# A change to a kernel

A Trainium2 kernel in raw Bass for eight cores. Each change is traced through the code before it is run; then its result is given, and at the end why.

## The inputs

From the reference program:

~~~python
kernel_name = 'mk_macaron_d1_jaxref_1024_54a90f'
def setup_inputs(seed: int = 0):
    np.random.seed(seed)
    _w = jnp.asarray
    def _L0_attn_setup():
        import jax, jax.numpy as jnp
        import numpy as np
        D_IN = 1024
        D_ATT = 1024
        D_OUT = 1024
        N, S = (8, 4096)
        key = jax.random.key(seed)
        ks = jax.random.split(key, 5)
        sc_in = 1.0 / np.sqrt(D_IN)
        sc_att = 1.0 / np.sqrt(D_ATT)
        return {'x': jax.random.normal(ks[0], (N, S, D_IN), dtype=jnp.float32), 'Wq': jax.random.normal(ks[1], (D_IN, D_ATT), dtype=jnp.float32) * sc_in, 'bq': jnp.zeros((D_ATT,), dtype=jnp.float32), 'Wk': jax.random.normal(ks[2], (D_IN, D_ATT), dtype=jnp.float32) * sc_in, 'bk': jnp.zeros((D_ATT,), dtype=jnp.float32), 'Wv': jax.random.normal(ks[3], (D_IN, D_ATT), dtype=jnp.float32) * sc_in, 'bv': jnp.zeros((D_ATT,), dtype=jnp.float32), 'Wo': jax.random.normal(ks[4], (D_ATT, D_OUT), dtype=jnp.float32) * sc_att, 'bo': jnp.zeros((D_OUT,), dtype=jnp.float32)}
    _L0_attn_in = _L0_attn_setup()
    def _L0_ffn_setup():
        import jax, jax.numpy as jnp
        import numpy as np
        D_MODEL = 1024
        key = jax.random.key(seed)
        k_x, k_w, k_a1, k_a2 = jax.random.split(key, 4)
        x = jax.random.normal(k_x, (4, 2048, D_MODEL), dtype=jnp.float32)
        weight = jax.random.normal(k_w, (D_MODEL, D_MODEL), dtype=jnp.float32) * 0.02
        aux_weight1 = jax.random.normal(k_a1, (D_MODEL, D_MODEL), dtype=jnp.float32) * 0.02
        aux_weight2 = jax.random.normal(k_a2, (D_MODEL, D_MODEL), dtype=jnp.float32) * 0.02
        bias = jnp.zeros((D_MODEL,), dtype=jnp.float32)
        return {'x': x, 'weight': weight, 'aux_weight1': aux_weight1, 'aux_weight2': aux_weight2, 'bias': bias}
    _L0_ffn_in = _L0_ffn_setup()
    _d = {
        "L0_attn_x": _L0_attn_in["x"],
        "L0_attn_Wq": _L0_attn_in["Wq"],
        "L0_attn_bq": _L0_attn_in["bq"],
        "L0_attn_Wk": _L0_attn_in["Wk"],
        "L0_attn_bk": _L0_attn_in["bk"],
        "L0_attn_Wv": _L0_attn_in["Wv"],
        "L0_attn_bv": _L0_attn_in["bv"],
        "L0_attn_Wo": _L0_attn_in["Wo"],
        "L0_attn_bo": _L0_attn_in["bo"],
        "L0_ffn_weight": _L0_ffn_in["weight"],
        "L0_ffn_aux_weight1": _L0_ffn_in["aux_weight1"],
        "L0_ffn_aux_weight2": _L0_ffn_in["aux_weight2"],
        "L0_ffn_bias": _L0_ffn_in["bias"],
    }
    _x0 = _d["L0_attn_x"]
    _d["L0_attn_x"] = jax.random.normal(jax.random.fold_in(jax.random.key(seed), 1), (32, 2048, 1024), dtype=_x0.dtype)
    del _x0
    return _d
~~~

## The kernel

This version passes the check below. Parts that the changes do not touch are left out, as marked.

~~~python
import numpy as np
import concourse.bass as bass
import concourse.mybir as mybir
from concourse.bass_utils import run_bass_kernel_spmd
F32 = mybir.dt.float32
BF16 = mybir.dt.bfloat16
AF = mybir.ActivationFunctionType
ALU = mybir.AluOpType
AX = mybir.AxisListType
NCORES = 8
SEQ_PER_CORE = 4
S_LEN = 2048
D = 1024
TILE = 512
NT = SEQ_PER_CORE * S_LEN // TILE
NB = 4 * NT
TPS = S_LEN // TILE
NCH = D // 128
def build_program():
    nc = bass.Bass("TRN2", target_bir_lowering=False)
    x_d = nc.dram_tensor("x", [SEQ_PER_CORE * S_LEN, D], F32, kind="ExternalInput").ap()
    wt_d = nc.dram_tensor("Wt", [D, D], F32, kind="ExternalInput").ap()
    a1_d = nc.dram_tensor("A1", [D, D], F32, kind="ExternalInput").ap()
    a2_d = nc.dram_tensor("A2", [D, D], F32, kind="ExternalInput").ap()
    wq_d = nc.dram_tensor("Wq", [D, D], F32, kind="ExternalInput").ap()
    wk_d = nc.dram_tensor("Wk", [D, D], F32, kind="ExternalInput").ap()
    wv_d = nc.dram_tensor("Wv", [D, D], F32, kind="ExternalInput").ap()
# ... lines 28 to 34 stand in the diff
    def sb(name, cols, dt=F32):
        return nc.alloc_sbuf_tensor(name, [128, cols], dt).ap()
    Mb = sb("Mb", NCH * D, BF16)
    W1 = sb("W1", NCH * D, BF16)
    W2 = sb("W2", NCH * D, BF16)
    W3 = sb("W3", NCH * D, BF16)
    XR = [sb(f"xr{i}", 4 * D) for i in range(3)]
    BF, BO = sb("BF", D), sb("BO", D)
    Tr = [sb(f"tr{i}", D) for i in range(4)]
    U = [sb(f"u{i}", D, BF16) for i in range(4)]
    UF = [sb(f"uf{i}", D, BF16) for i in range(4)]
# ... lines 46 to 53 stand in the diff
    bvK = sb("bvK", NCH)
    bst = [sb(f"bst{i}", 12) for i in range(2)]
    mv = {n: [sb(f"mv{n}_{i}", 2) for i in range(4)] for n in (1, 2)}
# ... lines 57 to 68 stand in the diff
    s_x = [sem(f"s_x{i}") for i in range(3)]
    s_y1st = [sem(f"s_y1st{i}") for i in range(3)]
    s_u2st = [sem(f"s_u2st{i}") for i in range(2)]
# ... lines 72 to 106 stand in the diff
            s.dma_start(out=XR[k % 3].rearrange("p (sb d) -> p sb d", d=D),
                        in_=x_d[k * TILE:(k + 1) * TILE, :].rearrange("(sb p) d -> p sb d", p=128),
                        ).then_inc(s_x[k % 3], 16)
        for c in range(NCH):
            s.wait_ge(s_w1[0][c], 32)
        load_x(0)
        s.dma_start(out=BF, in_=brow_d["bfn"].partition_broadcast(128)).then_inc(s_bf, 16)
        for c in range(NCH):
            s.wait_ge(s_a2[c], 16)
        load_x(1)
        load_x(2)
        s.dma_start(out=BO, in_=brow_d["bo"].partition_broadcast(128)).then_inc(s_bo, 16)
# ... lines 119 to 125 stand in the diff
                s.wait_ge(a_n2, 4 * (k + 1))
                load_x(k + 3)
        def load_y1(k):
            s.dma_start(out=XR[yslot(k)], in_=y1sp[k]).then_inc(s_y1ld[yslot(k)], 16)
        def load_u2(k):
            s.dma_start(out=U2F[k % 2], in_=u2sp[k]).then_inc(s_u2ld[k % 2], 16)
        for i in range(3):
            s.wait_ge(s_y1st[i], 16 * ((NT + 2 - i) // 3))
        for i in range(2):
            s.wait_ge(s_u2st[i], 16 * (NT // 2))
        s.wait_ge(a_n2, NB)
        load_y1(0)
        load_y1(1)
        s.wait_ge(p_v, 8 * (NT - 1))
        load_u2(0)
        s.wait_ge(p_v, 8 * NT)
        load_u2(1)
        for k in range(NT + 1):
            if k + 2 < NT:
                s.wait_ge(p_q, 8 * (k + 1))
                load_u2(k + 2)
            if k >= 1:
                for sb_ in range(4):
                    b = 4 * (k - 1) + sb_
                    s.wait_ge(v_out, b + 1)
                    s.dma_start(out=out_d[128 * b:128 * b + 128, :],
                                in_=XR[yslot(k - 1)][:, D * sb_: D * sb_ + D]).then_inc(s_out[yslot(k - 1)], 16)
            if k + 2 < NT:
# ... lines 154 to 156 left out
        for i in range(3):
            s.wait_ge(s_out[yslot(i)], 64 * ((NT + 2 - i) // 3))
    def gpsimd_program(g):
        def load_chunk(dst, src, c, done, lo=0, hi=D):
            g.dma_start(out=dst[:, D * c + lo: D * c + hi], in_=src[128 * c: 128 * c + 128, lo:hi]).then_inc(done, 16)
        def load(dst, src, done):
            g.dma_start(out=dst.rearrange("p (c d) -> p c d", d=D),
                        in_=src.rearrange("(c p) d -> p c d", p=128)).then_inc(done, 16)
        for c in range(NCH):
            load_chunk(W2, a1_d, c, s_w1[0][c])
            load_chunk(W1, wt_d, c, s_w1[0][c], 0, 512)
        for c in range(NCH):
            load_chunk(W1, wt_d, c, s_w1[1][c], 512, D)
# ... lines 170 to 172 left out
        def rstd_ln1(b):
            r = rs[1][b % 4]
            g.wait_ge(v_s1, b + 1)
            if b >= 4:
                g.wait_ge(v_n1, b - 3)
            g.tensor_tensor(out=r[:, 1:2], in0=r[:, 0:1], in1=c_mhalf, op=ALU.pow).then_inc(g_r1, 1)
        def rstd_ln2(b):
            r = rs[2][b % 4]
            g.wait_ge(v_s2, b + 1)
            if b >= 4:
                g.wait_ge(a_n2, b - 3)
            g.tensor_tensor(out=r[:, 1:2], in0=r[:, 0:1], in1=c_mhalf, op=ALU.pow).then_inc(g_r2, 1)
        def rstd_act(b, ready, freed, done):
            m, r = mv[2][b % 4], rs[2][b % 4]
            g.wait_ge(ready, b + 1)
            if b >= 4:
                g.wait_ge(freed, b - 3)
            g.tensor_scalar(out=r[:, 0:1], in0=m[:, 1:2], scalar1=1e-5, scalar2=None, op0=ALU.add)
            g.drain()
            g.tensor_tensor(out=r[:, 1:2], in0=r[:, 0:1], in1=c_mhalf, op=ALU.pow)
            g.drain()
            g.tensor_scalar(out=r[:, 2:3], in0=m[:, 0:1], scalar1=r[:, 1:2], scalar2=-1.0,
                            op0=ALU.mult, op1=ALU.mult).then_inc(done, 1)
        g.wait_ge(p_pt, 16)
        load(W1, wk_d, s_wk)
        load(W2, wv_d, s_wv)
        for b in range(8):
# ... lines 200 to 212 stand in the diff
            g.tensor_scalar(out=r[:, 0:1], in0=m[:, 1:2], scalar1=1e-5, scalar2=None, op0=ALU.add)
            g.tensor_scalar(out=r[:, 2:3], in0=m[:, 0:1], scalar1=-1.0, scalar2=None, op0=ALU.mult)
            g.drain()
# ... lines 216 to 226 stand in the diff
        for h in range(2):
            for c in range(NCH):
                t.wait_ge(s_w1[h][c], 32 if h == 0 else 16)
                for m in range(NCH):
                    if h == 1 and c == 0:
                        if m % 2 == 0:
# ... lines 233 to 245 stand in the diff
            t.wait_ge(s_a2[c], 16)
            for m in range(4):
                if c == 0:
# ... lines 249 to 255 stand in the diff
            for h in range(2):
                for c in range(NCH):
                    ins = t.matmul(out=pair[:, 512 * h: 512 * h + 512], lhsT=lhs[:, lcols(c): lcols(c) + 128],
                                   rhs=rhs[:, D * c + 512 * h: D * c + 512 * h + 512],
                                   start=(c == 0), stop=(c == NCH - 1))
            return ins
        def chunk_matmul(bank, w, c, fm):
            for d in range(NCH):
# ... lines 264 to 279 stand in the diff
                        t.wait_ge(v_m, 4)
                    if b == 0 and h == 0:
                        t.wait_ge(a_m, max(c + 1, 5))
                    ins = t.matmul(out=F1PAIR(b)[:, 512 * h: 512 * h + 512],
                                   lhsT=UF[b % 4][:, 128 * c: 128 * c + 128],
# ... lines 285 to 330 stand in the diff
                t.wait_ge(s_wk, 16)
# ... lines 332 to 344 stand in the diff
        t.wait_ge(s_wq, 16)
        def q_chunk(k, c):
# ... lines 347 to 479 stand in the diff
            a.activation(out=Tr[b % 4], in_=Tr[b % 4], func=AF.Tanh).then_inc(a_th1, 1)
# ... lines 481 to 501 stand in the diff
            if n >= 4:
                a.wait_ge(v_kv, n - 3)
# ... lines 504 to 523 stand in the diff
            a.wait_ge(p_q, n + 1)
            if n >= 4:
                a.wait_ge(v_V, n - 3)
            else:
                a.wait_ge(v_kv, 8 * NT)
            a.activation(out=ER[n % 4], in_=qbank(k, c), func=AF.Exp, bias=bcol["bq"][:, c:c + 1], scale=1.0)
            a.activation(out=RR[n % 4], in_=qbank(k, c), func=AF.Relu, bias=bcol["bq"][:, c:c + 1],
                         scale=1.0).then_inc(a_q, 1)
        def den_ln(k, c):
            n = 8 * k + c
            i = NCH * (k // TPS) + c
            a.wait_ge(v_qf, n + 1)
            a.activation(out=RR[n % 4], in_=ER[n % 4], func=AF.Ln, bias=c_eps6,
                         scale=Ksum[:, i:i + 1]).then_inc(a_ln, 1)
        def den_inv(k, c):
            n = 8 * k + c
            a.wait_ge(a_ln, n + 1)
            a.activation(out=RR[n % 4], in_=RR[n % 4], func=AF.Exp, scale=-1.0).then_inc(a_w, 1)
        def gelu(k, q):
            b = 4 * k + q
            a.wait_ge(v_bo, b + 1)
            a.activation(out=Tr[b % 4], in_=Tr[b % 4], func=AF.Gelu_apprx_tanh).then_inc(a_g, 1)
        def tanh2(k, q):
# ... lines 547 to 588 stand in the diff
        v.memset(c_mhalf, -0.5)
        v.memset(c_eps6, 1e-6).then_inc(v_const, 1)
# ... lines 591 to 598 stand in the diff
            v.drain()
            return v.bn_aggr(out=m, in_=w)
        def xrows(b):
            return XR[(b // 4) % 3][:, D * (b % 4): D * (b % 4) + D]
        def yrows(b):
            return XR[yslot(b // 4)][:, D * (b % 4): D * (b % 4) + D]
        def stats1(b):
            if b % 4 == 0:
                v.wait_ge(s_x[(b // 4) % 3], 16 * (b // 12 + 1))
            v.wait_ge(v_s1, b)
            moments(xrows(b), bst[0], mv[1][b % 4])
            v.drain()
            v.tensor_scalar(out=rs[1][b % 4][:, 0:1], in0=mv[1][b % 4][:, 1:2], scalar1=1e-5, scalar2=None,
                            op0=ALU.add).then_inc(v_s1, 1)
# ... lines 613 to 621 stand in the diff
            v.wait_ge(p_f1, b + 1)
            v.tensor_tensor(out=Tr[b % 4], in0=F1PAIR(b), in1=BF, op=ALU.add).then_inc(v_b1, 1)
        def resid1(b):
            v.wait_ge(a_th1, b + 1)
            v.scalar_tensor_tensor(out=xrows(b), in0=Tr[b % 4], scalar=0.5, in1=xrows(b),
                                   op0=ALU.mult, op1=ALU.add).then_inc(v_y1, 1)
        def stats2(b):
            if b >= 4:
                v.wait_ge(a_n2, b - 3)
            v.wait_ge(v_y1, b + 1)
            v.wait_ge(v_s2, b)
            moments(xrows(b), bst[1], mv[2][b % 4])
            v.drain()
            v.tensor_scalar(out=rs[2][b % 4][:, 2:3], in0=mv[2][b % 4][:, 0:1], scalar1=-1.0, scalar2=None, op0=ALU.mult)
            v.tensor_scalar(out=rs[2][b % 4][:, 0:1], in0=mv[2][b % 4][:, 1:2], scalar1=1e-5, scalar2=None,
                            op0=ALU.add).then_inc(v_s2, 1)
        def k_feature(k, c):
            n = 8 * k + c
            v.wait_ge(a_kr, n + 1)
            v.scalar_tensor_tensor(out=ER[n % 4], in0=ER[n % 4], scalar=1.0, in1=RR[n % 4],
                                   op0=ALU.min, op1=ALU.add, accum_out=KsumP[:, n:n + 1])
            v.drain()
        def kv_product(k, c):
            n = 8 * k + c
            v.wait_ge(p_v, n + 1)
            v.scalar_tensor_tensor(out=RR[n % 4], in0=vbank(c), scalar=1.0, in1=ER[n % 4],
                                   op0=ALU.mult, op1=ALU.mult, accum_out=KVP[:, n:n + 1]).then_inc(v_kv, 1)
        def sequence_sums(i):
            w = NCH * TPS
            Ks, KVs = Ksum[:, NCH * i: NCH * i + NCH], KV[:, NCH * i: NCH * i + NCH]
            v.drain()
            v.tensor_reduce(out=Ks, in_=KsumP[:, w * i: w * i + w].rearrange("p (t c) -> p c t", c=NCH),
                            axis=AX.X, op=ALU.add)
            v.tensor_reduce(out=KVs, in_=KVP[:, w * i: w * i + w].rearrange("p (t c) -> p c t", c=NCH),
                            axis=AX.X, op=ALU.add)
            v.drain()
            v.tensor_tensor(out=bvK, in0=bcol["bv"], in1=Ks, op=ALU.mult)
            v.drain()
            v.tensor_tensor(out=KVs, in0=KVs, in1=bvK, op=ALU.add).then_inc(v_sum, 1)
        for b in range(4):
            stats1(b)
        for b in range(4):
# ... lines 664 to 670 stand in the diff
        norm1(5)
        v.wait_ge(s_bf, 16)
        v.wait_ge(s_bcol, 48)
        bias1(0)
        for b in range(5):
            bias1(b + 1)
            resid1(b)
            stats2(b)
            if b == 3:
                norm1(6)
        norm1(7)
        stats1(8)
        resid1(5)
        stats2(5)
        for j in range(NB):
            k, q = j // 4, j % 4
            if j + 8 < NB:
                norm1(j + 8)
            if j + 6 < NB:
                bias1(j + 6)
            if j + 9 < NB:
                stats1(j + 9)
            if j + 6 < NB:
# ... lines 694 to 696 left out
            if j + 6 < NB:
                stats2(j + 6)
            k_feature(k, 2 * q + 1)
            kv_product(k, 2 * q + 1)
            if j % 16 == 15:
                sequence_sums(j // 16)
        v.wait_ge(v_sum, SEQ_PER_CORE)
        v.wait_ge(s_bo, 16)
        def q_feature(k, c):
            n = 8 * k + c
            v.wait_ge(a_q, n + 1)
            v.scalar_tensor_tensor(out=ER[n % 4], in0=ER[n % 4], scalar=1.0, in1=RR[n % 4],
                                   op0=ALU.min, op1=ALU.add).then_inc(v_qf, 1)
        def attend(k, c):
            n = 8 * k + c
            i = NCH * (k // TPS) + c
# ... lines 713 to 725 stand in the diff
            v.tensor_tensor(out=Tr[b % 4], in0=OPAIR[q], in1=BO, op=ALU.add).then_inc(v_bo, 1)
        def resid2(k, q):
            b = 4 * k + q
            if q == 0:
                v.wait_ge(s_y1ld[yslot(k)], 16 * (k // 3 + 1))
            v.wait_ge(a_g, b + 1)
            v.tensor_tensor(out=yrows(b), in0=yrows(b), in1=Tr[b % 4], op=ALU.add).then_inc(v_y2, 1)
        def stats3(b):
            if b >= 4:
                v.wait_ge(g_n3, b - 3)
            v.wait_ge(v_y2, b + 1)
            v.wait_ge(v_s3, b)
            moments(yrows(b), bst[b % 2], mv[2][b % 4]).then_inc(v_s3, 1)
# ... lines 739 to 745 stand in the diff
            v.scalar_tensor_tensor(out=yrows(b), in0=Tf[b % 4], scalar=0.5, in1=yrows(b),
# ... lines 747 to 780 stand in the diff
                bias_f(k - 1, 2)
                bias_f(k - 1, 3)
# ... lines 783 to 813 stand in the diff
        block.gpsimd(gpsimd_program)
        block.tensor(tensor_program)
        block.scalar(scalar_program)
        block.vector(vector_program)
    return nc
# ... lines 819 to 825 stand in the diff
    Wv = np.ascontiguousarray(np.asarray(L0_attn_Wv, np.float32))
    Wo = np.ascontiguousarray(np.asarray(L0_attn_Wo, np.float32))
    W = np.asarray(L0_ffn_weight, np.float32)
    A1 = np.ascontiguousarray(np.asarray(L0_ffn_aux_weight1, np.float32))
    A2 = np.ascontiguousarray(np.asarray(L0_ffn_aux_weight2, np.float32))
    Wt = np.ascontiguousarray(W.T)
    def bias_fm(b):
# ... lines 833 to 839 stand in the diff
        xs = x[ci * SEQ_PER_CORE:(ci + 1) * SEQ_PER_CORE].reshape(SEQ_PER_CORE * S_LEN, D)
        in_maps.append({
            "x": np.ascontiguousarray(xs),
            "Wt": Wt, "A1": A1, "A2": A2,
# ... lines 844 to 850 stand in the diff
                          for r in res.results], axis=0)
    return out
~~~

## The check

Each version is built for the chip and then run in the instruction-level simulator with its race detector on. The run must end, and the outputs must be finite and agree with the reference within bounds. A version can fail by a data race, a semaphore race, a deadlock, NaN or inf, wrong values, a read of memory that it has not written, or a refusal by the build. The simulator fills memory that was never written with NaN and refuses most reads of bytes that still belong to an earlier tile.

## Change 1, to the kernel above

~~~diff
--- before.py
+++ after.py
@@ -28,7 +28,6 @@
     wo_d = nc.dram_tensor("Wo", [D, D], F32, kind="ExternalInput").ap()
     bcol_d = {n: nc.dram_tensor(n, [128, NCH], F32, kind="ExternalInput").ap() for n in ("bq", "bk", "bv")}
     brow_d = {n: nc.dram_tensor(n, [D], F32, kind="ExternalInput").ap() for n in ("bo", "bfn")}
-    ibf_d = nc.dram_tensor("Ibf", [128, 128], BF16, kind="ExternalInput").ap()
     out_d = nc.dram_tensor("out", [SEQ_PER_CORE * S_LEN, D], F32, kind="ExternalOutput").ap()
     y1sp = nc.dram_tensor("y1sp", [NT, 128, 4 * D], F32, kind="Internal").ap()
     u2sp = nc.dram_tensor("u2sp", [NT, 128, 4 * D], BF16, kind="Internal").ap()
@@ -46,8 +45,7 @@
     U2F = [sb(f"u2f{i}", 4 * D, BF16) for i in range(2)]
     ER = [sb(f"er{i}", TILE) for i in range(4)]
     RR = [sb(f"rr{i}", TILE) for i in range(4)]
-    Vb = [sb(f"vb{i}", 4 * D, BF16) for i in range(2)]
-    ibf = sb("ibf", 128, BF16)
+    W4 = sb("W4", NCH * D, BF16)
     bcol = {n: sb(n + "_s", NCH) for n in ("bq", "bk", "bv")}
     KsumP, KVP = sb("KsumP", NCH * NT), sb("KVP", NCH * NT)
     Ksum, KV = sb("Ksum", NCH * SEQ_PER_CORE), sb("KV", NCH * SEQ_PER_CORE)
@@ -57,12 +55,12 @@
     rs = {n: [sb(f"rs{n}_{i}", 3) for i in range(4)] for n in (1, 2)}
     nb = [sb(f"nb{i}", 1) for i in range(4)]
     c_mhalf, c_eps6 = sb("c_mhalf", 1), sb("c_eps6", 1)
+    Ab = [W1[:, 4 * D * i: 4 * D * i + 4 * D] for i in range(2)]
     Tf = [W2.bitcast(F32)[:, D * i: D * i + D] for i in range(4)]
-    PP = [nc.alloc_psum_tensor(f"pp{i}", [128, D], F32).ap() for i in range(3)]
-    psT = [nc.alloc_psum_tensor(f"psT{i}", [128, D], BF16).ap() for i in range(2)]
-    PB = [PP[i // 2][:, 512 * (i % 2): 512 * (i % 2) + 512] for i in range(6)] + [p.bitcast(F32) for p in psT]
+    PP = [nc.alloc_psum_tensor(f"pp{i}", [128, D], F32).ap() for i in range(4)]
+    HB = [PP[i // 2][:, 512 * (i % 2): 512 * (i % 2) + 512] for i in range(8)]
     sem = nc.alloc_semaphore
-    s_ibf, s_bcol, s_bf, s_bo = sem("s_ibf"), sem("s_bcol"), sem("s_bf"), sem("s_bo")
+    s_bcol, s_bf, s_bo = sem("s_bcol"), sem("s_bf"), sem("s_bo")
     s_w1 = [[sem(f"s_w1_{h}_{c}") for c in range(NCH)] for h in range(2)]
     s_a2 = [sem(f"s_a2_{c}") for c in range(NCH)]
     s_wk, s_wv, s_wq, s_wo = sem("s_wk"), sem("s_wv"), sem("s_wq"), sem("s_wo")
@@ -72,35 +70,36 @@
     s_y1ld = [sem(f"s_y1ld{i}") for i in range(3)]
     s_u2ld = [sem(f"s_u2ld{i}") for i in range(2)]
     s_out = [sem(f"s_out{i}") for i in range(3)]
-    p_pt, p_m, p_t1, p_f1, p_t2, p_k, p_v = (sem(n) for n in ("p_pt", "p_m", "p_t1", "p_f1", "p_t2", "p_k", "p_v"))
-    p_q, p_t3, p_o, p_f2 = (sem(n) for n in ("p_q", "p_t3", "p_o", "p_f2"))
+    s_u1t = [sem(f"s_u1t{i}") for i in range(4)]
+    s_u2t = [sem(f"s_u2t{i}") for i in range(4)]
+    s_u3t = [sem(f"s_u3t{i}") for i in range(4)]
+    p_pt, p_m, p_f1, p_k, p_v = (sem(n) for n in ("p_pt", "p_m", "p_f1", "p_k", "p_v"))
+    p_q, p_o, p_f2 = (sem(n) for n in ("p_q", "p_o", "p_f2"))
     a_nb = sem("a_nb")
-    a_pt, a_m, a_t1, a_th1, a_n2, a_t2, a_kr = (sem(n) for n in ("a_pt", "a_m", "a_t1", "a_th1", "a_n2", "a_t2", "a_kr"))
+    a_pt, a_m, a_th1, a_n2, a_kr = (sem(n) for n in ("a_pt", "a_m", "a_th1", "a_n2", "a_kr"))
     a_q, a_ln, a_w, a_g, a_th2 = (sem(n) for n in ("a_q", "a_ln", "a_w", "a_g", "a_th2"))
     v_pt, v_m = sem("v_pt"), sem("v_m")
     v_const, v_s1, v_n1, v_b1, v_y1, v_s2, v_kv, v_sum = (
         sem(n) for n in ("v_const", "v_s1", "v_n1", "v_b1", "v_y1", "v_s2", "v_kv", "v_sum"))
-    v_qf, v_V, v_t3, v_bo, v_y2, v_s3, v_bf, v_out = (
-        sem(n) for n in ("v_qf", "v_V", "v_t3", "v_bo", "v_y2", "v_s3", "v_bf", "v_out"))
+    v_qf, v_V, v_bo, v_y2, v_s3, v_bf, v_out = (
+        sem(n) for n in ("v_qf", "v_V", "v_bo", "v_y2", "v_s3", "v_bf", "v_out"))
     g_r1, g_r2, g_n3 = sem("g_r1"), sem("g_r2"), sem("g_n3")
     def yslot(k):
         return (k + 1) % 3
-    HB = [PP[i // 2][:, 512 * (i % 2): 512 * (i % 2) + 512] for i in range(6)]
-    QHALF = (5, 1, 0, 4, 2, 0, 1, 0)
-    OPAIR = [PP[1], PP[2], PP[1], PP[0]]
-    FPAIR = [PP[2], PP[1], PP[2], PP[0]]
+    OPAIR = [PP[3], PP[2], PP[1], PP[3]]
     def qbank(k, c):
-        return HB[c % 6] if k == 0 else HB[QHALF[c]]
+        return HB[(0, 1, 6, 7, 2, 3, 4, 5)[c] if k == 0 else (1, 4, 6, 2, 4, 7, 1, 6)[c]]
+    def fpair(k, q):
+        return PP[(0, 1, 1, 0)[q] if k + 1 < NT else q]
     def U1BUF(b):
         return U[b] if b < 4 else U[b % 2]
     def F1PAIR(b):
-        return PP[b % 3] if b < 7 else PP[0]
+        return PP[b % 4] if b < 7 else PP[3 * (b % 2)]
     def kbank(c):
         return PP[1 + c % 2][:, 0:512]
     def vbank(c):
         return PP[1 + c % 2][:, 512:1024]
     def sync_program(s):
-        s.dma_start(out=ibf, in_=ibf_d).then_inc(s_ibf, 16)
         for n in ("bq", "bk", "bv"):
             s.dma_start(out=bcol[n], in_=bcol_d[n]).then_inc(s_bcol, 16)
         def load_x(k):
@@ -119,7 +118,8 @@
         for k in range(NT):
             s.wait_ge(v_y1, 4 * (k + 1))
             s.dma_start(out=y1sp[k], in_=XR[k % 3]).then_inc(s_y1st[k % 3], 16)
-            s.wait_ge(a_t2, 4 * (k + 1))
+            for q in range(4):
+                s.wait_ge(s_u2t[q], 16 * (k + 1))
             s.dma_start(out=u2sp[k], in_=U2F[k % 2]).then_inc(s_u2st[k % 2], 16)
             if k + 3 < NT:
                 s.wait_ge(s_y1st[k % 3], 16 * (k // 3 + 1))
@@ -200,13 +200,12 @@
             rstd_ln1(b)
         g.wait_ge(p_m, 8)
         load(W3, wq_d, s_wq)
+        load(W4, wo_d, s_wo)
         for j in range(-6, NB):
             if 8 <= j + 9 < NB:
                 rstd_ln1(j + 9)
             if 0 <= j + 6 < NB:
                 rstd_ln2(j + 6)
-        g.wait_ge(p_k, 8 * NT)
-        load(W1, wo_d, s_wo)
         def norm3(b):
             m, r = mv[2][b % 4], rs[2][b % 4]
             g.wait_ge(v_s3, b + 1)
@@ -216,11 +215,13 @@
             g.tensor_tensor(out=r[:, 1:2], in0=r[:, 0:1], in1=c_mhalf, op=ALU.pow)
             g.drain()
             if b >= 4:
-                g.wait_ge(p_t3, b - 3)
+                g.wait_ge(s_u3t[b % 4], 16 * (b // 4))
             g.tensor_scalar(out=U[b % 4], in0=XR[yslot(b // 4)][:, D * (b % 4): D * (b % 4) + D], scalar1=r[:, 2:3],
                             scalar2=r[:, 1:2], op0=ALU.add, op1=ALU.mult).then_inc(g_n3, 1)
         g.wait_ge(a_n2, NB)
-        g.wait_ge(p_t2, NB)
+        for q in range(4):
+            g.wait_ge(s_u1t[q], 16 * (NB // 4))
+            g.wait_ge(s_u2t[q], 16 * (NB // 4))
         for b in range(NB):
             norm3(b)
     def tensor_program(t):
@@ -233,13 +234,13 @@
                             t.wait_ge(a_pt, m // 2 + 1)
                         else:
                             t.wait_ge(v_pt, m // 2 + 1)
-                    ins = t.matmul(out=PB[m], lhsT=W2[:, D * c + 128 * m: D * c + 128 * m + 128],
+                    ins = t.matmul(out=HB[m], lhsT=W2[:, D * c + 128 * m: D * c + 128 * m + 128],
                                    rhs=W1[:, D * c + 512 * h: D * c + 512 * h + 512],
                                    start=(c == 0), stop=(c == NCH - 1))
                     if c == NCH - 1:
                         ins.then_inc(p_pt, 1)
         def m_matmul(m, h, c, bank):
-            return t.matmul(out=bank, lhsT=Vb[c // 4][:, D * (c % 4) + 128 * m: D * (c % 4) + 128 * m + 128],
+            return t.matmul(out=bank, lhsT=W4[:, D * c + 128 * m: D * c + 128 * m + 128],
                             rhs=W3[:, D * c + 512 * h: D * c + 512 * h + 512],
                             start=(c == 0), stop=(c == NCH - 1))
         for c in range(NCH):
@@ -249,7 +250,7 @@
                     t.wait_ge(a_pt, 5 + m)
                     t.wait_ge(v_pt, 5 + m)
                 for h in range(2):
-                    ins = m_matmul(m, h, c, PB[2 * m + h])
+                    ins = m_matmul(m, h, c, HB[2 * m + h])
                 if c == NCH - 1:
                     ins.then_inc(p_m, 1)
         def block_matmul(pair, lhs, lcols, rhs):
@@ -264,16 +265,12 @@
                 ins = t.matmul(out=bank, lhsT=w[:, D * d + 128 * c: D * d + 128 * c + 128],
                                rhs=fm[:, TILE * d: TILE * d + TILE], start=(d == 0), stop=(d == NCH - 1))
             return ins
-        def block_transpose(bank, u):
-            for c in range(NCH):
-                ins = t.transpose(out=bank[:, 128 * c: 128 * c + 128], in_=u[:, 128 * c: 128 * c + 128], identity=ibf)
-            return ins
         def ffn1(b):
-            if b >= 7:
-                t.wait_ge(v_b1, b)
-            elif b >= 3:
-                t.wait_ge(v_b1, b - 2)
-            t.wait_ge(a_t1, b + 1)
+            if b >= 9:
+                t.wait_ge(v_b1, b - 1)
+            elif b >= 4:
+                t.wait_ge(v_b1, b - 3)
+            t.wait_ge(s_u1t[b % 4], 16 * (b // 4 + 1))
             for h in range(2):
                 for c in range(NCH):
                     if b == 0 and h == 0 and c == 0:
@@ -285,46 +282,28 @@
                                    rhs=Mb[:, D * c + 512 * h: D * c + 512 * h + 512],
                                    start=(c == 0), stop=(c == NCH - 1))
             ins.then_inc(p_f1, 1)
-        def u1_transpose(b):
-            t.wait_ge(v_n1, b + 1)
-            if b >= 1:
-                t.wait_ge(a_t1, b)
-            block_transpose(psT[0], U1BUF(b)).then_inc(p_t1, 1)
-        def u2_transpose(b):
-            t.wait_ge(a_n2, b + 1)
-            if b >= 1:
-                t.wait_ge(a_t2, b)
-            block_transpose(psT[1], U[2 + b % 2]).then_inc(p_t2, 1)
         def k_chunk(k, c):
             if c == 0:
-                t.wait_ge(a_t2, 4 * k + 4)
+                for q in range(4):
+                    t.wait_ge(s_u2t[q], 16 * (k + 1))
             n = 8 * k + c
             if n >= 2:
                 t.wait_ge(a_kr, n - 1)
             else:
-                t.wait_ge(v_b1, 5 + n)
+                t.wait_ge(v_b1, 6 + n)
             chunk_matmul(kbank(c), W1, c, U2F[k % 2]).then_inc(p_k, 1)
         def v_chunk(k, c):
             n = 8 * k + c
             if n >= 2:
                 t.wait_ge(v_kv, n - 1)
             chunk_matmul(vbank(c), W2, c, U2F[k % 2]).then_inc(p_v, 1)
-        t.wait_ge(s_ibf, 16)
         for m in range(4, NCH):
-            bank = (0, 1, 2, 1)[m - 4]
-            if m == 7:
-                t.wait_ge(a_m, 6)
-            else:
-                t.wait_ge(a_m, m - 3)
-                t.wait_ge(v_m, m - 3)
+            t.wait_ge(a_m, m - 3)
+            t.wait_ge(v_m, m - 3)
             for h in range(2):
                 for c in range(NCH):
-                    ins = m_matmul(m, h, c, PP[bank][:, 512 * h: 512 * h + 512])
+                    ins = m_matmul(m, h, c, PP[m - 4][:, 512 * h: 512 * h + 512])
             ins.then_inc(p_m, 1)
-            if m == 4:
-                t.wait_ge(a_m, 4)
-                t.wait_ge(v_m, 4)
-            u1_transpose(m - 4)
         for j in range(-6, NB):
             k, q = j // 4, j % 4
             if j == 0:
@@ -332,13 +311,9 @@
                 t.wait_ge(s_wv, 16)
             if 0 <= j + 6 < NB:
                 ffn1(j + 6)
-            if 4 <= j + 7 < NB:
-                u1_transpose(j + 7)
             if j >= 0:
                 k_chunk(k, 2 * q)
                 v_chunk(k, 2 * q)
-            if 0 <= j + 4 < NB:
-                u2_transpose(j + 4)
             if j >= 0:
                 k_chunk(k, 2 * q + 1)
                 v_chunk(k, 2 * q + 1)
@@ -347,133 +322,117 @@
             if c == 0:
                 t.wait_ge(s_u2ld[k % 2], 16 * (k // 2 + 1))
             if k >= 1:
-                if c in (0, 3):
+                if c == 0:
+                    if k == 1:
+                        t.wait_ge(a_q, 2)
+                    else:
+                        t.wait_ge(v_bf, 4 * (k - 1))
+                elif c == 1:
                     t.wait_ge(v_bo, 4 * (k - 1) + 2)
-                elif c in (1, 2):
+                elif c in (2, 5):
                     t.wait_ge(v_bo, 4 * k)
+                elif c == 3:
+                    t.wait_ge(v_bo, 4 * (k - 1) + 3)
                 elif c == 4:
-                    t.wait_ge(v_bo, 4 * (k - 1) + 3)
-                elif c == 5:
+                    t.wait_ge(a_q, 8 * k + 2)
+                elif c == 6:
+                    t.wait_ge(v_bf, 4 * (k - 1) + 1)
+                else:
                     t.wait_ge(a_q, 8 * k + 3)
-                elif c == 6:
-                    t.wait_ge(a_q, 8 * k + 2)
-                else:
-                    t.wait_ge(a_q, 8 * k + 6)
-            elif c < 2:
+            elif c < 4:
                 t.wait_ge(v_b1, NB)
-            elif c == 2:
+            elif c == 4:
                 t.wait_ge(a_kr, 8 * NT - 1)
-            elif c == 3:
+            elif c == 5:
                 t.wait_ge(v_kv, 8 * NT - 1)
-            elif c == 4:
+            elif c == 6:
                 t.wait_ge(a_kr, 8 * NT)
-            elif c == 5:
+            else:
                 t.wait_ge(v_kv, 8 * NT)
-            else:
-                t.wait_ge(a_q, c - 5)
             chunk_matmul(qbank(k, c), W3, c, U2F[k % 2]).then_inc(p_q, 1)
-        def u3_transpose(b):
-            t.wait_ge(g_n3, b + 1)
-            if b >= 2:
-                t.wait_ge(v_t3, b - 1)
-            block_transpose(psT[b % 2], U[b % 4]).then_inc(p_t3, 1)
         def o_block(k, q):
             if q == 0:
                 if k == 0:
                     t.wait_ge(s_wo, 16)
-                    t.wait_ge(a_q, 4)
-                else:
-                    t.wait_ge(v_bf, 4 * (k - 1) + 2)
+                t.wait_ge(a_q, 8 * k + (4 if k == 0 else 8))
             elif q == 1:
+                t.wait_ge(a_q, 8 * k + (8 if k == 0 else 5))
+                if k >= 1:
+                    t.wait_ge(v_bo, 4 * (k - 1) + 2)
+            elif q == 2:
                 if k == 0:
                     t.wait_ge(a_q, 6)
                 else:
                     t.wait_ge(v_bf, 4 * (k - 1) + 3)
-            elif q == 2:
+            else:
                 t.wait_ge(v_bo, 4 * k + 1)
-            else:
-                if k == 0:
-                    t.wait_ge(a_q, 8)
-                else:
-                    t.wait_ge(v_bf, 4 * k)
             for h in range(2):
                 for c in range(NCH):
                     if q == 0 and h == 0:
                         t.wait_ge(v_V, 8 * k + c + 1)
                     ins = t.matmul(out=OPAIR[q][:, 512 * h: 512 * h + 512],
-                                   lhsT=Vb[k % 2][:, TILE * c + 128 * q: TILE * c + 128 * q + 128],
-                                   rhs=W1[:, D * c + 512 * h: D * c + 512 * h + 512],
+                                   lhsT=Ab[k % 2][:, TILE * c + 128 * q: TILE * c + 128 * q + 128],
+                                   rhs=W4[:, D * c + 512 * h: D * c + 512 * h + 512],
                                    start=(c == 0), stop=(c == NCH - 1))
             ins.then_inc(p_o, 1)
         def ffn2(k, q):
             b = 4 * k + q
             if q == 0:
+                if k >= 1:
+                    t.wait_ge(v_bf, 4 * k)
                 if k + 1 < NT:
-                    t.wait_ge(a_q, 8 * (k + 1) + 4)
-                else:
-                    t.wait_ge(v_bo, 4 * k + 2)
+                    t.wait_ge(a_q, 8 * (k + 1) + 1)
+            elif k + 1 == NT:
+                t.wait_ge(v_bo, 4 * k + (3, 2, 4)[q - 1])
             elif q == 1:
-                if k + 1 < NT:
-                    t.wait_ge(a_q, 8 * (k + 1) + 5)
-                else:
-                    t.wait_ge(v_bo, 4 * k + 3)
+                t.wait_ge(a_q, 8 * (k + 1) + 4)
             elif q == 2:
-                t.wait_ge(v_bf, b - 1)
+                t.wait_ge(v_bf, b)
             else:
-                if k + 1 < NT:
-                    t.wait_ge(a_q, 8 * (k + 1) + 8)
-                else:
-                    t.wait_ge(v_bo, 4 * k + 4)
-            t.wait_ge(v_t3, b + 1)
-            block_matmul(FPAIR[q], UF[b % 4], lambda c: 128 * c, Mb).then_inc(p_f2, 1)
+                t.wait_ge(a_q, 8 * (k + 1) + 7)
+            t.wait_ge(s_u3t[q], 16 * (k + 1))
+            block_matmul(fpair(k, q), UF[b % 4], lambda c: 128 * c, Mb).then_inc(p_f2, 1)
         for k in range(NT):
             q_chunk(k, 0)
             q_chunk(k, 1)
             q_chunk(k, 2)
             if k >= 1:
-                u3_transpose(4 * (k - 1) + 0)
+                ffn2(k - 1, 0)
             q_chunk(k, 3)
             q_chunk(k, 4)
             q_chunk(k, 5)
-            if k >= 1:
-                ffn2(k - 1, 0)
-                u3_transpose(4 * (k - 1) + 1)
             q_chunk(k, 6)
             if k >= 1:
-                u3_transpose(4 * (k - 1) + 2)
                 ffn2(k - 1, 1)
             q_chunk(k, 7)
             if k >= 1:
-                u3_transpose(4 * (k - 1) + 3)
                 ffn2(k - 1, 2)
                 ffn2(k - 1, 3)
             o_block(k, 0)
             o_block(k, 1)
             o_block(k, 2)
             o_block(k, 3)
-        u3_transpose(NB - 4)
-        for q in range(1, 4):
-            u3_transpose(NB - 4 + q)
-            ffn2(NT - 1, q - 1)
-        ffn2(NT - 1, 3)
+        for q in range(4):
+            ffn2(NT - 1, q)
     def scalar_program(a):
         for h in range(2):
             for m in range(0, NCH, 2):
                 a.wait_ge(p_pt, 8 * h + m + 1)
-                a.activation(out=Vb[m // 4][:, D * (m % 4) + 512 * h: D * (m % 4) + 512 * h + 512], in_=PB[m],
+                a.activation(out=W4[:, D * m + 512 * h: D * m + 512 * h + 512], in_=HB[m],
                              func=AF.Copy).then_inc(a_pt, 1)
-        def u1_out(b):
-            a.wait_ge(p_t1, b + 1)
+        def u1_turn(b):
+            a.wait_ge(v_n1, b + 1)
             if b >= 4:
                 a.wait_ge(p_f1, b - 3)
-            a.activation(out=UF[b % 4], in_=psT[0], func=AF.Copy).then_inc(a_t1, 1)
+            a.dma_start(out=UF[b % 4].rearrange("p (c t) -> p c t", t=128), in_=U1BUF(b),
+                        transpose=True).then_inc(s_u1t[b % 4], 16)
         for m in range(4):
             a.wait_ge(p_m, m + 1)
-            a.activation(out=Mb[:, D * m: D * m + 512], in_=PB[2 * m], func=AF.Copy).then_inc(a_m, 1)
+            a.activation(out=Mb[:, D * m: D * m + 512], in_=HB[2 * m], func=AF.Copy).then_inc(a_m, 1)
         for m in range(4, NCH):
             a.wait_ge(p_m, m + 1)
-            a.activation(out=Mb[:, D * m: D * m + D], in_=PP[(0, 1, 2, 1)[m - 4]], func=AF.Copy).then_inc(a_m, 1)
-            u1_out(m - 4)
+            a.activation(out=Mb[:, D * m: D * m + D], in_=PP[m - 4], func=AF.Copy).then_inc(a_m, 1)
+            u1_turn(m - 4)
         a.wait_ge(s_bcol, 48)
         def tanh1(b):
             a.wait_ge(v_b1, b + 1)
@@ -481,21 +440,23 @@
         def norm2(b):
             a.wait_ge(g_r2, b + 1)
             if b >= 2:
-                a.wait_ge(p_t2, b - 1)
+                a.wait_ge(s_u2t[(b - 2) % 4], 16 * ((b - 2) // 4 + 1))
+            else:
+                a.wait_ge(s_u1t[2 + b], 16)
             a.activation(out=nb[b % 4], in_=rs[2][b % 4][:, 2:3], func=AF.Copy,
                          scale=rs[2][b % 4][:, 1:2]).then_inc(a_nb, 1)
             a.wait_ge(a_nb, b + 1)
             a.activation(out=U[2 + b % 2], in_=XR[(b // 4) % 3][:, D * (b % 4): D * (b % 4) + D], func=AF.Identity,
                          bias=nb[b % 4], scale=rs[2][b % 4][:, 1:2]).then_inc(a_n2, 1)
-        def u2_out(b):
+        def u2_turn(b):
             k = b // 4
-            a.wait_ge(p_t2, b + 1)
+            a.wait_ge(a_n2, b + 1)
             if k >= 2 and b % 4 == 0:
                 a.wait_ge(p_v, 8 * (k - 1))
                 a.wait_ge(s_u2st[k % 2], 16 * (k // 2))
             fm = U2F[k % 2].rearrange("p (c t) -> p c t", t=TILE)
-            a.activation(out=fm[:, :, 128 * (b % 4): 128 * (b % 4) + 128],
-                         in_=psT[1].rearrange("p (c t) -> p c t", t=128), func=AF.Copy).then_inc(a_t2, 1)
+            a.dma_start(out=fm[:, :, 128 * (b % 4): 128 * (b % 4) + 128], in_=U[2 + b % 2],
+                        transpose=True).then_inc(s_u2t[b % 4], 16)
         def k_out(k, c):
             n = 8 * k + c
             a.wait_ge(p_k, n + 1)
@@ -504,20 +465,22 @@
             a.activation(out=ER[n % 4], in_=kbank(c), func=AF.Exp, bias=bcol["bk"][:, c:c + 1], scale=1.0)
             a.activation(out=RR[n % 4], in_=kbank(c), func=AF.Relu, bias=bcol["bk"][:, c:c + 1],
                          scale=1.0).then_inc(a_kr, 1)
+        u1_turn(4)
+        u1_turn(5)
         for j in range(-7, NB):
             k, q = j // 4, j % 4
             if 0 <= j + 6 < NB:
                 tanh1(j + 6)
             if j >= 0:
                 k_out(k, 2 * q)
-            if 4 <= j + 7 < NB:
-                u1_out(j + 7)
+            if 6 <= j + 8 < NB:
+                u1_turn(j + 8)
             if 0 <= j + 5 < NB:
                 norm2(j + 5)
-            if 0 <= j + 4 < NB:
-                u2_out(j + 4)
             if j >= 0:
                 k_out(k, 2 * q + 1)
+            if 0 <= j + 5 < NB:
+                u2_turn(j + 5)
         a.wait_ge(v_sum, SEQ_PER_CORE)
         def q_out(k, c):
             n = 8 * k + c
@@ -547,42 +510,57 @@
             b = 4 * k + q
             a.wait_ge(v_bf, b + 1)
             a.activation(out=Tf[q], in_=Tf[q], func=AF.Tanh).then_inc(a_th2, 1)
+        def u3_turn(b):
+            a.wait_ge(g_n3, b + 1)
+            a.wait_ge(p_f1, NB)
+            if b >= 4:
+                a.wait_ge(p_f2, b - 3)
+            a.dma_start(out=UF[b % 4].rearrange("p (c t) -> p c t", t=128), in_=U[b % 4],
+                        transpose=True).then_inc(s_u3t[b % 4], 16)
         for k in range(NT):
             q_out(k, 0)
             q_out(k, 1)
+            den_ln(k, 0)
             q_out(k, 2)
+            den_inv(k, 0)
+            den_ln(k, 1)
+            if k >= 1:
+                u3_turn(4 * (k - 1) + 1)
+            den_inv(k, 1)
             q_out(k, 3)
-            den_ln(k, 0)
-            den_ln(k, 1)
-            den_inv(k, 0)
-            den_inv(k, 1)
+            q_out(k, 4)
             den_ln(k, 2)
-            q_out(k, 4)
+            if k >= 1:
+                u3_turn(4 * (k - 1) + 2)
+            den_ln(k, 3)
             den_inv(k, 2)
-            den_ln(k, 3)
             q_out(k, 5)
+            den_ln(k, 4)
             den_inv(k, 3)
+            if k >= 1:
+                u3_turn(4 * (k - 1) + 3)
             q_out(k, 6)
-            den_ln(k, 4)
+            den_inv(k, 4)
             den_ln(k, 5)
-            den_inv(k, 4)
             q_out(k, 7)
+            den_inv(k, 5)
             den_ln(k, 6)
-            den_inv(k, 5)
             den_ln(k, 7)
             den_inv(k, 6)
             den_inv(k, 7)
             if k >= 1:
                 tanh2(k - 1, 0)
+            gelu(k, 0)
+            if k >= 1:
                 tanh2(k - 1, 1)
-            gelu(k, 0)
-            if k >= 1:
                 tanh2(k - 1, 2)
+                tanh2(k - 1, 3)
             gelu(k, 1)
-            if k >= 1:
-                tanh2(k - 1, 3)
             gelu(k, 2)
+            u3_turn(4 * k + 0)
             gelu(k, 3)
+        for q in range(1, 4):
+            u3_turn(4 * (NT - 1) + q)
         for q in range(4):
             tanh2(NT - 1, q)
     def vector_program(v):
@@ -591,8 +569,8 @@
         for h in range(2):
             for m in range(1, NCH, 2):
                 v.wait_ge(p_pt, 8 * h + m + 1)
-                v.tensor_copy(out=Vb[m // 4][:, D * (m % 4) + 512 * h: D * (m % 4) + 512 * h + 512],
-                              in_=PB[m]).then_inc(v_pt, 1)
+                v.tensor_copy(out=W4[:, D * m + 512 * h: D * m + 512 * h + 512],
+                              in_=HB[m]).then_inc(v_pt, 1)
         def moments(rows, w, m):
             v.bn_stats(out=w[:, 0:6], in_=rows[:, 0:512])
             v.bn_stats(out=w[:, 6:12], in_=rows[:, 512:1024])
@@ -613,9 +591,9 @@
         def norm1(b):
             v.wait_ge(g_r1, b + 1)
             if b >= 6:
-                v.wait_ge(p_t1, b - 1)
+                v.wait_ge(s_u1t[(b - 2) % 4], 16 * ((b - 2) // 4 + 1))
             elif b >= 4:
-                v.wait_ge(p_t1, b - 3)
+                v.wait_ge(s_u1t[b - 4], 16)
             v.tensor_scalar(out=U1BUF(b), in0=xrows(b), scalar1=mv[1][b % 4][:, 0:1], scalar2=rs[1][b % 4][:, 1:2],
                             op0=ALU.subtract, op1=ALU.mult).then_inc(v_n1, 1)
         def bias1(b):
@@ -664,7 +642,7 @@
             norm1(b)
         for m in range(4):
             v.wait_ge(p_m, m + 1)
-            v.tensor_copy(out=Mb[:, D * m + 512: D * m + D], in_=PB[2 * m + 1]).then_inc(v_m, 1)
+            v.tensor_copy(out=Mb[:, D * m + 512: D * m + D], in_=HB[2 * m + 1]).then_inc(v_m, 1)
         for b in range(4, 8):
             stats1(b)
         norm1(4)
@@ -713,13 +691,8 @@
             v.wait_ge(a_w, n + 1)
             if k >= 2 and c == 0:
                 v.wait_ge(p_o, 4 * (k - 1))
-            v.scalar_tensor_tensor(out=Vb[k % 2][:, TILE * c: TILE * c + TILE], in0=ER[n % 4], scalar=KV[:, i:i + 1],
+            v.scalar_tensor_tensor(out=Ab[k % 2][:, TILE * c: TILE * c + TILE], in0=ER[n % 4], scalar=KV[:, i:i + 1],
                                    in1=RR[n % 4], op0=ALU.mult, op1=ALU.mult).then_inc(v_V, 1)
-        def u3_out(b):
-            v.wait_ge(p_t3, b + 1)
-            if b >= 4:
-                v.wait_ge(p_f2, b - 3)
-            v.tensor_copy(out=UF[b % 4], in_=psT[b % 2]).then_inc(v_t3, 1)
         def bias_o(k, q):
             b = 4 * k + q
             v.wait_ge(p_o, b + 1)
@@ -739,7 +712,9 @@
         def bias_f(k, q):
             b = 4 * k + q
             v.wait_ge(p_f2, b + 1)
-            v.tensor_tensor(out=Tf[q], in0=FPAIR[q], in1=BF, op=ALU.add).then_inc(v_bf, 1)
+            if k >= 1:
+                v.wait_ge(v_out, b - 3)
+            v.tensor_tensor(out=Tf[q], in0=fpair(k, q), in1=BF, op=ALU.add).then_inc(v_bf, 1)
         def resid3(b):
             v.wait_ge(a_th2, b + 1)
             v.wait_ge(g_n3, b + 1)
@@ -747,34 +722,34 @@
                                    op0=ALU.mult, op1=ALU.add).then_inc(v_out, 1)
         for k in range(NT):
             q_feature(k, 0)
+            if k >= 1:
+                stats3(4 * (k - 1) + 2)
             q_feature(k, 1)
+            if k >= 1:
+                resid2(k - 1, 3)
+                bias_f(k - 1, 0)
+            attend(k, 0)
             q_feature(k, 2)
             if k >= 1:
                 stats3(4 * (k - 1) + 3)
-            attend(k, 0)
+            q_feature(k, 3)
             attend(k, 1)
-            q_feature(k, 3)
-            if k >= 1:
-                u3_out(4 * (k - 1) + 1)
+            if k >= 2:
+                resid3(4 * (k - 2) + 1)
             q_feature(k, 4)
             attend(k, 2)
-            if k >= 1:
-                u3_out(4 * (k - 1) + 2)
-                bias_f(k - 1, 0)
+            q_feature(k, 5)
+            if k >= 1:
+                bias_f(k - 1, 1)
             attend(k, 3)
-            q_feature(k, 5)
             if k >= 2:
                 resid3(4 * (k - 2) + 2)
             q_feature(k, 6)
-            if k >= 2:
-                resid3(4 * (k - 2) + 3)
-            if k >= 1:
-                u3_out(4 * (k - 1) + 3)
             attend(k, 4)
             q_feature(k, 7)
             attend(k, 5)
-            if k >= 1:
-                bias_f(k - 1, 1)
+            if k >= 2:
+                resid3(4 * (k - 2) + 3)
             attend(k, 6)
             attend(k, 7)
             if k >= 1:
@@ -783,31 +758,24 @@
             bias_o(k, 0)
             if k >= 1:
                 resid3(4 * (k - 1) + 0)
-                resid3(4 * (k - 1) + 1)
             resid2(k, 0)
+            stats3(4 * k + 0)
             bias_o(k, 1)
-            stats3(4 * k + 0)
             bias_o(k, 2)
+            bias_o(k, 3)
             resid2(k, 1)
-            bias_o(k, 3)
             resid2(k, 2)
             stats3(4 * k + 1)
-            stats3(4 * k + 2)
-            resid2(k, 3)
-            u3_out(4 * k + 0)
+        stats3(NB - 2)
+        resid2(NT - 1, 3)
+        stats3(NB - 1)
+        resid3(NB - 7)
         resid3(NB - 6)
         resid3(NB - 5)
-        stats3(NB - 1)
-        u3_out(NB - 3)
-        bias_f(NT - 1, 0)
-        u3_out(NB - 2)
-        u3_out(NB - 1)
-        bias_f(NT - 1, 1)
-        resid3(NB - 4)
-        bias_f(NT - 1, 2)
-        resid3(NB - 3)
-        bias_f(NT - 1, 3)
-        resid3(NB - 2)
+        for q in range(4):
+            bias_f(NT - 1, q)
+            if q >= 1:
+                resid3(NB - 5 + q)
         resid3(NB - 1)
     with nc.Block() as block:
         block.sync(sync_program)
@@ -819,7 +787,6 @@
 def kernel(L0_attn_x, L0_attn_Wq, L0_attn_bq, L0_attn_Wk, L0_attn_bk,
            L0_attn_Wv, L0_attn_bv, L0_attn_Wo, L0_attn_bo,
            L0_ffn_weight, L0_ffn_aux_weight1, L0_ffn_aux_weight2, L0_ffn_bias):
-    import ml_dtypes
     x = np.ascontiguousarray(np.asarray(L0_attn_x, dtype=np.float32))
     Wq = np.ascontiguousarray(np.asarray(L0_attn_Wq, np.float32))
     Wk = np.ascontiguousarray(np.asarray(L0_attn_Wk, np.float32))
@@ -833,7 +800,6 @@
         return np.ascontiguousarray(np.asarray(b, np.float32).reshape(NCH, 128).T)
     def bias_row(b):
         return np.ascontiguousarray(np.asarray(b, np.float32))
-    identbf = np.eye(128, dtype=np.float32).astype(ml_dtypes.bfloat16)
     nc = build_program()
     in_maps = []
     for ci in range(NCORES):
@@ -844,7 +810,6 @@
             "Wq": Wq, "Wk": Wk, "Wv": Wv, "Wo": Wo,
             "bq": bias_fm(L0_attn_bq), "bk": bias_fm(L0_attn_bk), "bv": bias_fm(L0_attn_bv),
             "bo": bias_row(L0_attn_bo), "bfn": bias_row(L0_ffn_bias),
-            "Ibf": identbf,
         })
     res = run_bass_kernel_spmd(nc, in_maps, core_ids=list(range(NCORES)))
     out = np.concatenate([r["out"].reshape(SEQ_PER_CORE, S_LEN, D)
~~~

### Trace

1. The hunks in order.
- Inputs: `Ibf` goes.
- SBUF: `Vb` and `ibf` go; `W4` (8192 bf16 columns) comes; `Ab` becomes two 4096-column views of `W1`.
- PSUM: `PP` grows from 3 to 4 pairs, `psT` goes, and `HB` covers 8 banks.
- Semaphores: `s_u1t`, `s_u2t`, `s_u3t` (four each) replace `p_t*`, `a_t*`, `v_t3`.
- Bank maps: `qbank`, `OPAIR`, `fpair`, `F1PAIR`.
- Sync: the u2 store waits on `s_u2t`.
- GpSimd: `Wo` goes early into `W4`; `norm3` waits on `s_u3t`.
- Tensor: PE transposes removed, waits rewritten.
- Scalar: `u1_turn`, `u2_turn`, `u3_turn` issue DMA transposes; order changed.
- Vector: `u3_out` gone, `bias_f` waits on `v_out`, order changed.
- Host: the identity is dropped.

2. Space and names. `Vb` was 2*4096*2 = 16 KiB per partition, `W4` is 16 KiB, and `ibf` leaves, so SBUF does not grow. Four `[128,1024]` fp32 pairs fill exactly 8 banks. About 100 semaphores are below the 256 on the core, of which some are reserved. Every printed use of `PB`, `Vb`, `psT` and `QHALF` is rewritten.

3. Weight product. Copies for `h` fill `W4[D*m+512*h]` (Scalar even m, Vector odd m). `m_matmul` for m<4 reads only columns 0..511 of each chunk, the h=0 half, after `a_pt >= 5` and `v_pt >= 5`. For m>=4 it reads the h=1 half, after the earlier waits reached 5+3 = 8. `PP[m-4]` waits for `a_m, m-3` and `v_m, m-3`, both drains of that pair. `load(W4, wo_d, s_wo)` follows `p_m >= 8`, which counts the last reader of `W4`. Closed.

4. Transpose legality. The operands are bf16, source and destination are SBUF, the partition dim is 128, and the issuer is Scalar. The Trainium skill's DMA page restricts the plain transpose to HWDGE, 2-byte types and SBUF destinations; all hold. It warns that two transposing streams corrupt each other; all three turns are on the Scalar queue, hence one stream. The output view is `[p, c, t]` with `UF[:,128*c+t]`, and `ffn1` takes `UF[:,128*c:...]` as feature chunk c. Right values need transposed row 128*c+p at (p,c); the Trainium skill does not say how a 3-D output is walked. That stays a small residual doubt.

5. `U` and `UF` in phase 1. `u1_turn(b)` waits `v_n1 >= b+1` and `p_f1 >= b-3`, so `UF[b%4]` is free and the previous transfer on `s_u1t[b%4]` was consumed. `norm1(4)` reuses U[0] after `s_u1t[0] >= 16`; `norm1(6)` after `s_u1t[0] >= 32` (b=4); `norm1(7)` after `s_u1t[1] >= 32` (b=5). `norm2(0)` and `norm2(1)` take U[2] and U[3] after `s_u1t[2]`, `s_u1t[3]`; from b=2, `s_u2t[(b-2)%4]`. So each semaphore has one transfer in flight, and the skill's shared-semaphore hazard does not arise.

6. `U2F`. `u2_turn(8)` needs `p_v >= 8` and `s_u2st[0] >= 16`: tile 0's readers and store are done. `k_chunk(k,0)` and the store wait on all four `s_u2t` at 16*(k+1).

7. Phase 1 banks. ffn1(4) to (7) reuse PP0..PP3 after `v_b1 >= 1..4`. ffn1(8), PP0, waits 5; ffn1(9), PP3, waits 8, its prior user being 7. K/V take PP1 and PP2: n=0 waits `v_b1 >= 6` (b=5, PP1), n=1 waits 7 (b=6, PP2). ffn1(0) waits `a_m` up to 8, freeing all `PP`.

8. Deadlock in phase 1? Scalar at j=-2 does tanh1(4), u1_turn(6), norm2(3), u2_turn(3); j=-1 does tanh1(5), u1_turn(7). `norm1(6)` comes on Vector after stats2(3), needing tanh1(3) from j=-3. `norm1(7)` follows stats2(4), needing tanh1(4). At j=0, ffn1(6) needs u1_turn(6); bias1(6) feeds tanh1(6); k_chunk(0,0) needs u2_turn(3). In a middle trip, u2_turn(4k'), at j=4k'-5, waits for the V chunks of tile k'-2; its last `k_out` precedes it on Scalar. x loads follow `a_n2 >= 4(k+1)`, reached at j=4k-2, ahead of stats1(4k+12) at j=4k+3. Closed.

9. Phase change. `Ab` overlays K weights. Vector passed `p_v >= 8*NT` in the last `kv_product`, and Tensor orders all K chunks before that, so attend cannot overwrite live weights. GpSimd's `norm3` waits `a_n2 >= 64` and every `s_u1t`, `s_u2t` at 16*16, so the `U` buffers are free. `u3_turn` waits `p_f1, NB` for `UF`.

10. Phase 2 banks, k=0. q chunks use 0,1,6,7 (after `v_b1 >= 64`), then 2,3,4,5 after the last K/V drains: bank 2 `a_kr >= 127`, 3 `v_kv >= 127`, 4 and 5 at 128. O0 on PP3 waits `a_q >= 4`, O1 on PP2 8, O2 on PP1 6, O3 on PP3 `v_bo >= 1`.

11. Phase 2 banks, k>=1.
- PP0: q0 in bank 1 waits `v_bf >= 4(k-1)`; F0 waits `a_q >= 8k+1`; q6 in bank 1 waits `v_bf >= 4(k-1)+1`; F3 waits `a_q >= 8k+7`.
- PP1: q3 in bank 2 waits O2's drain; F1 waits `a_q >= 8k+4`; F2 waits bias_f 1; O2 waits `v_bf >= 4(k-1)+3`.
- PP2: q1 and q4 share bank 4 through `a_q >= 8k+2`; O1 waits `a_q >= 8k+5`.
- PP3: q2 (6), q5 (7) wait `v_bo >= 4k`; q7 (6) waits `a_q >= 8k+3`; O0 waits 8k+8.
- Last tile: F on PP0..3 waits `v_bf >= 60`, then `v_bo >= 63, 62, 64`, the drains of PP1, PP2, PP3.
All closed.

12. Phase 2 progress. Vector does bias_f(k-1,0) before attend 0; F0 follows q2 and needs u3_turn(4(k-1)), issued at the end of Scalar's previous trip, after stats3(4(k-1)), itself before bias_o 1. Scalar's Q4 needs attend 0, whose den_inv 0 precedes it. bias_f 1 sits before attend 3: F1 needs q6 (bias_f 0) and u3_turn(+1), issued before Q3. Q7 needs attend 3 and PE's q7 after F1; neither F1 nor attend 3 needs Q7. u3_turn(+3) needs stats3(+3), before qf3. Gelu 0 precedes tanh 1..3; resid3(k-1,0) needs only tanh 0. No cycle.

13. `Tf` and tail. bias_f(k,q) waits `v_out >= b-3`; resid3(b-4) stands earlier on Vector in each case: (k-2,1) before bias_f 1, (k-2,2),(k-2,3) before bias_f 2,3. At the end, NB-7..NB-5 precede the last bias_f calls, and NB-4..NB-1 follow. Outputs of tile k-1 finish in trip k+1, ahead of the slot's next `resid2` in trip k+2; the reload lines 154 to 156 are left out.

14. Weighing. No race, bank clash or cycle was found. The riskiest new access is the DMA transpose reading and writing `U`/`UF`/`U2F`; the waits `s_u2t[(b-2) % 4]` and `p_f1, b - 3` close its reuse. The doubt left is the 3-D output of the transpose, which could give wrong values or a refusal. The forecast is a pass.

Verdict before the run: it passes the check (chance of passing: 84 in 100).

### Result

The version passed the check. It also gave the right result on a Trainium2 chip.

## Why change 1 passed

A near version failed with a data race:

~~~text
RaceCondition: Single-core race (core 0)
WRITE(W2) without proper synchronization with prior op READ(W2) which is DVE instruction #1139, but this WRITE is only synchronized with DVE instructions through #1138.
Prior Instruction I-14041 : DVE TensorScalarPtr out=[dt.float32@xr1_set+1024:[[4096, 128], [1, 1024]]] in=[dt.float32@W2_set+1024:[[4096, 128], [1, 1024]], 0.5, dt.float32@xr1_set+1024:[[4096, 128], [1, 1024]]] op0=AluOpType.mult reverse0=False op1=AluOpType.add reverse1=False apply_transpose=False is_tensor_scalar_addr=False is_scalar_tensor_tensor=True is_tensor_tensor_scan=False negate_second_output=False  update:S[v_out]++1
[cut]
~~~

From that version to this one:

~~~diff
--- before.py
+++ after.py
@@ -713,4 +713,6 @@
             b = 4 * k + q
             v.wait_ge(p_f2, b + 1)
+            if k >= 1:
+                v.wait_ge(v_out, b - 3)
             v.tensor_tensor(out=Tf[q], in0=fpair(k, q), in1=BF, op=ALU.add).then_inc(v_bf, 1)
         def resid3(b):
~~~

The easiest place to break is the reuse of `Tf[q]` on Vector. `resid3(b)` reads `Tf[b % 4]`, and the next tile's `bias_f` overwrites the same columns. Both run on Vector, yet the checker does not take program order there as ordering: its message calls the write synchronized only "through #1138". The rule comes from the message.

The near version lacks `v.wait_ge(v_out, b - 3)`. The reported read has `W2_set+1024`, which is `Tf[1]`, `xr1_set+1024`, and the update `v_out`, so it is a `resid3` with q = 1. The message does not name the writer; likely it is `bias_f(1, 1)` in trip 2, after `resid3(1)`. A path fits the numbers: `q_feature(2, 5)` waits `a_q` >= 22, and `q_out(2, 5)` waits `v_V` >= 18, which is `attend(2, 1)`, the instruction just before `resid3(1)`. That covers #1138 but not #1139.

With the added line, b = 5 waits `v_out` >= 2, which `resid3(1)` supplies. Each `resid3(b-4)` stands earlier on Vector, so the wait cannot block itself for ever.

In the kernel before the change, `bias_f` had no such wait. A likely cover was `ffn2` waiting on `v_t3`, raised on Vector by `u3_out` after the earlier `resid3`, for the blocks where that order holds.

The trace in hindsight. The forecast was right. Step 13 decided it: it quotes the `v_out` wait and places each `resid3(b-4)` before it, though step 14 ranked the transposes as riskier.

Step 11 is false in "q0 in bank 1 waits v_bf >= 4(k-1)" at k = 1: there it waits `a_q` >= 2. Step 12 is false in "resid3(k-1,0) needs only tanh 0": it also waits `g_n3`. Step 13 is false in "NB-4..NB-1 follow": `resid3(NB-4)` and `resid3(NB-3)` run before the last `bias_f`, each after its own.

The run settles step 4's doubt about the 3-D transpose view, in the simulator and on the chip. The reload on left-out lines stayed unread.

To carry over. When work is moved between engines and a handshake disappears, check each buffer that one Vector instruction reads and a later Vector instruction overwrites: this checker wants a wait that covers the read itself, not the instruction before it, or an explicit drain between the two.
